# A change to a kernel

A Trainium2 kernel in Tile. Each change is traced through the code before it is run; then its result is given, and at the end why.

## The reference

~~~python
import numpy as np
import jax
import jax.numpy as jnp
def _softmax(x, axis=-1):
    return jax.nn.softmax(x, axis=axis)
def _gelu(x):
    return jax.nn.gelu(x, approximate=True)
def _silu(x):
    return jax.nn.silu(x)
def _sigmoid(x):
    return jax.nn.sigmoid(x)
def _layernorm(x, axis=-1, eps=1e-05):
    m = jnp.mean(x, axis=axis, keepdims=True)
    v = jnp.var(x, axis=axis, keepdims=True)
    return (x - m) / jnp.sqrt(v + eps)
def _scatter_add(tgt, idx, src, axis=0):
    return tgt.at[idx].add(src)
def _segment_sum(src, seg, n):
    return jax.ops.segment_sum(src, seg, n)
kernel_name = 'mk_macaron_d1_jaxref_r8_2f255a'
def setup_inputs(seed: int=0):
    np.random.seed(seed)
    _w = jnp.asarray
    def _L0_attn_setup():
        import jax, jax.numpy as jnp
        import numpy as np
        D_INNER = 256
        D_STATE = 16
        key = jax.random.key(seed)
        k1, k2 = jax.random.split(key)
        B, L = (4, 256)
        x = jax.random.normal(k1, (B, L, D_INNER), dtype=jnp.float32)
        A_init = jnp.arange(1, D_STATE + 1, dtype=jnp.float32)
        A_log = jnp.log(jnp.broadcast_to(A_init[None, :], (D_INNER, D_STATE)))
        D = jnp.ones((D_INNER,), dtype=jnp.float32)
        fan_in = D_INNER
        bound = 1.0 / np.sqrt(fan_in)
        W_xproj = jax.random.uniform(k2, (D_INNER + 2 * D_STATE, D_INNER), minval=-bound, maxval=bound, dtype=jnp.float32)
        return {'x': x, 'A_log': A_log, 'D': D, 'W_xproj': W_xproj}
    _L0_attn_in = _L0_attn_setup()
    def _L0_ffn_setup():
        import jax, jax.numpy as jnp
        import numpy as np
        E, TOPK, H, I, NSH = (8, 2, 256, 640, 2)
        B, S = (2, 128)
        key = jax.random.key(seed)
        ks = jax.random.split(key, 8)
        sc = 0.02
        return {'x': jax.random.normal(ks[0], (B, S, H), dtype=jnp.float32), 'w_router': jax.random.normal(ks[1], (E, H), dtype=jnp.float32), 'wg': jax.random.normal(ks[2], (E, I, H), dtype=jnp.float32) * sc, 'wu': jax.random.normal(ks[3], (E, I, H), dtype=jnp.float32) * sc, 'wd': jax.random.normal(ks[4], (E, H, I), dtype=jnp.float32) * sc, 'sg': jax.random.normal(ks[5], (NSH, I, H), dtype=jnp.float32) * sc, 'su': jax.random.normal(ks[6], (NSH, I, H), dtype=jnp.float32) * sc, 'sd': jax.random.normal(ks[7], (NSH, H, I), dtype=jnp.float32) * sc}
    _L0_ffn_in = _L0_ffn_setup()
    _d = {'L0_attn_x': _L0_attn_in['x'], 'L0_attn_A_log': _L0_attn_in['A_log'], 'L0_attn_D': _L0_attn_in['D'], 'L0_attn_W_xproj': _L0_attn_in['W_xproj'], 'L0_ffn_w_router': _L0_ffn_in['w_router'], 'L0_ffn_wg': _L0_ffn_in['wg'], 'L0_ffn_wu': _L0_ffn_in['wu'], 'L0_ffn_wd': _L0_ffn_in['wd'], 'L0_ffn_sg': _L0_ffn_in['sg'], 'L0_ffn_su': _L0_ffn_in['su'], 'L0_ffn_sd': _L0_ffn_in['sd']}
    _x0 = _d['L0_attn_x']
    _d['L0_attn_x'] = jax.random.normal(jax.random.fold_in(jax.random.key(seed), 1), (4, 256, 256), dtype=_x0.dtype)
    del _x0
    return _d
def reference(L0_attn_x, L0_attn_A_log, L0_attn_D, L0_attn_W_xproj, L0_ffn_w_router, L0_ffn_wg, L0_ffn_wu, L0_ffn_wd, L0_ffn_sg, L0_ffn_su, L0_ffn_sd):
    def _L0_attn_ref(x, A_log, D, W_xproj):
        import jax, jax.numpy as jnp
        import numpy as np
        D_INNER = 256
        D_STATE = 16
        Bsz, L, Dm = x.shape
        N = A_log.shape[1]
        x_proj = jnp.einsum('bld,ed->ble', x, W_xproj)
        dt = jax.nn.softplus(x_proj[..., :Dm])
        B_ssm = x_proj[..., Dm:Dm + N]
        C_ssm = x_proj[..., Dm + N:]
        A = -jnp.exp(A_log)
        def step(h, inp):
            x_t, dt_t, B_t, C_t = inp
            A_bar = jnp.exp(dt_t[..., None] * A)
            B_bar = dt_t[..., None] * B_t[:, None, :]
            h = A_bar * h + B_bar * x_t[..., None]
            y_t = jnp.einsum('bdn,bn->bd', h, C_t) + D * x_t
            return (h, y_t)
        xs = (jnp.swapaxes(x, 0, 1), jnp.swapaxes(dt, 0, 1), jnp.swapaxes(B_ssm, 0, 1), jnp.swapaxes(C_ssm, 0, 1))
        h0 = jnp.zeros((Bsz, Dm, N), dtype=x.dtype)
        _, ys = jax.lax.scan(step, h0, xs)
        return jnp.swapaxes(ys, 0, 1)
    def _L0_ffn_ref(x, w_router, wg, wu, wd, sg, su, sd):
        import jax, jax.numpy as jnp
        import numpy as np
        E, TOPK, H, I, NSH = (8, 2, 256, 640, 2)
        B, S = (2, 128)
        b, s, h = x.shape
        xt = x.reshape(-1, h)
        T = xt.shape[0]
        logits = jnp.einsum('th,eh->te', xt.astype(jnp.float32), w_router.astype(jnp.float32))
        scores = jax.nn.sigmoid(logits)
        topk_w, topk_i = jax.lax.top_k(scores, TOPK)
        topk_w = topk_w / jnp.sum(topk_w, axis=-1, keepdims=True)
        comb = jnp.zeros((T, E), dtype=xt.dtype)
        comb = comb.at[jnp.arange(T)[:, None], topk_i].add(topk_w.astype(xt.dtype))
        gate = jax.nn.silu(jnp.einsum('th,eih->tei', xt, wg))
        up = jnp.einsum('th,eih->tei', xt, wu)
        expert_out = jnp.einsum('tei,ehi->teh', gate * up, wd)
        out = jnp.einsum('te,teh->th', comb, expert_out)
        sgate = jax.nn.silu(jnp.einsum('th,jih->tji', xt, sg))
        sup = jnp.einsum('th,jih->tji', xt, su)
        out = out + jnp.einsum('tji,jhi->th', sgate * sup, sd)
        return out.reshape(b, s, h)
    x = L0_attn_x
    x = x + 0.5 * _L0_ffn_ref(_layernorm(x, axis=-1), L0_ffn_w_router, L0_ffn_wg, L0_ffn_wu, L0_ffn_wd, L0_ffn_sg, L0_ffn_su, L0_ffn_sd)
    x = x + _L0_attn_ref(_layernorm(x, axis=-1), L0_attn_A_log, L0_attn_D, L0_attn_W_xproj)
    x = x + 0.5 * _L0_ffn_ref(_layernorm(x, axis=-1), L0_ffn_w_router, L0_ffn_wg, L0_ffn_wu, L0_ffn_wd, L0_ffn_sg, L0_ffn_su, L0_ffn_sd)
    return x
_drawn_inputs = setup_inputs
def setup_inputs(seed=0):
    import zlib
    import numpy as np
    out = dict(_drawn_inputs(seed))
    spreads = {'L0_attn_D': (1.0, 0.2)}
    factors = {'L0_ffn_w_router': 4.585, 'L0_ffn_wg': 3.966, 'L0_ffn_wu': 3.882, 'L0_ffn_wd': 3.939}
    for name, (base, spread) in spreads.items():
        noise = np.random.default_rng([zlib.crc32(name.encode()), seed]).standard_normal(out[name].shape)
        drawn = base * np.exp(spread * noise) if base else spread * noise
        out[name] = jnp.asarray(drawn.astype(out[name].dtype))
    for name, factor in factors.items():
        out[name] = (out[name] * factor).astype(out[name].dtype)
    return out
~~~

## The kernel

This version passes the check below.

~~~python
from contextlib import ExitStack
import concourse.bass as bass
import concourse.tile as tile
from concourse import mybir
from concourse.masks import make_identity
from concourse._compat import with_exitstack
F32 = mybir.dt.float32
F16 = mybir.dt.float16
I32 = mybir.dt.int32
AF = mybir.ActivationFunctionType
ALU = mybir.AluOpType
AX = mybir.AxisListType
PSUM = bass.MemoryType.PSUM
DRAM = bass.MemoryType.DRAM
P = 128
T = 1024
H = 256
E = 8
NSH = 2
I = 640
NI = I // P
G2 = 2 * I
NB = 4
NT = T // P
NS = 16
NBLK = (2 * T) // P + E - 1
ROW = 2 * H
SX = 2.0 ** 11
SW = 2.0 ** 8
SH = 2.0 ** 4
SGU = 1.0 / (SX * SW)
SHU = SH * SGU
SY = 0.5 / (SH * SW)
LMIN = -87.25
DPRE = 5
PLO = ((6, 0), (7, 0), (8, 0), (7, 1))
LNACT = ()
BIG = 1.5 * P * 2.0 ** 23
S1N = 2
FIRST = (11, 4)
WIN = (40, 17, 17)
AHEAD = 4
FRONT = 2
LAG = 2
RGU = 6
DS = 3, (3, 4)
DW = 1, (2, 2)
SB = (2, 3, 1, 1)
HB = 3
BB = 3
NAB = 2
NUSUAL = 20
ALIAS = {"kv": "r_gt", "hotb": "r_eq", "bs": "r_pr", "mp": "r_gt", "nbk": "r_gt"}
CHUNKS = ((0, 256), (512, 256), (1024, 128))
PASSES = ((0, 0), (0, 1), (1, 0))
def _drain(g):
    for _ in g:
        pass
def _interleave(*gens):
    live = [[g, n, 0] for g, n in gens]
    while live:
        best = min(live, key=lambda s: s[2] / s[1])
        try:
            next(best[0])
            best[2] += 1
        except StopIteration:
            live.remove(best)
@with_exitstack
def kernel_body(ctx: ExitStack, tc: tile.TileContext, x, wgu, wd, wr, wx, alog, dvec, out):
    nc = tc.nc
    pool = lambda name, bufs, **kw: ctx.enter_context(tc.tile_pool(name=name, bufs=bufs, **kw))
    cp = pool("const", 1)
    wp = pool("weights", 1)
    xtp = pool("xT", 2)
    sm = pool("small", 2)
    dp = pool("dram", 1, space=DRAM)
    w_s = wp.tile([P, NSH, 3, 2, G2], F16, name="w_s")
    w_r = wp.tile([P, E, 3, 2, G2], F16, name="w_r")
    xa = cp.tile([P, NT, H], F32, name="xa")
    x_t = x.rearrange("b (t p) h -> p (b t) h", p=P)
    out_r = out.rearrange("b l h -> (b l) h")
    def region(i):
        return w_s[:, i] if i < NSH else w_r[:, i - NSH]
    def load_expert(i, last):
        e = E + i if i < NSH else i - NSH
        raws = []
        for n, src in enumerate((wgu[e, :, 0], wgu[e, :, 1], wd[e].rearrange("p c h -> p (c h)"))):
            if i == NSH + E - 1:
                for h in (0, I):
                    raw = last.tile([P, I], F32, tag="raw", name=f"raw{n}{h}", bufs=2)
                    nc.sync.dma_start(raw, src[:, h:h + I])
                    raws.append((n, h, I, raw))
            else:
                raw = region(i + 1)[:, n].rearrange("p a c -> p (a c)").bitcast(F32)
                nc.sync.dma_start(raw, src)
                raws.append((n, 0, G2, raw))
        return raws
    def split_expert(i, raws):
        dst = region(i)
        for n, c, w, raw in raws:
            hi, lo = dst[:, n, 0, c:c + w], dst[:, n, 1, c:c + w]
            if (i, n) in PLO:
                nc.scalar.activation(raw, raw, AF.Copy, scale=SW)
                nc.scalar.activation(hi, raw, AF.Copy)
                nc.gpsimd.tensor_tensor(lo, raw, hi, ALU.subtract)
                yield
                continue
            if n == 2 or n == 1 and i >= NSH and i % 2:
                nc.gpsimd.tensor_scalar(hi, raw, SW, 1.0, ALU.mult, ALU.mult)
            else:
                nc.scalar.activation(hi, raw, AF.Copy, scale=SW)
            nc.vector.scalar_tensor_tensor(lo, raw, SW, hi, ALU.mult, ALU.subtract)
            yield
    wr_sb = cp.tile([P, 2, E], F32, name="wr_sb")
    nc.sync.dma_start(xa[:, 0:2], x_t[:, 0:2])
    nc.sync.dma_start(xa[:, 2:4], x_t[:, 2:4])
    nc.sync.dma_start(wr_sb, wr)
    nc.sync.dma_start(xa[:, 4:NT], x_t[:, 4:NT])
    a_neg = cp.tile([P, 2, NS], F32, name="a_neg")
    nc.sync.dma_start(a_neg, alog)
    id32 = cp.tile([P, P], F32, name="id32")
    make_identity(nc, id32)
    id16 = cp.tile([P, P], F16, name="id16")
    nc.vector.tensor_copy(id16, id32)
    mhalf = cp.tile([P, 2], F32, name="mhalf")
    nc.vector.memset(mhalf, -0.5)
    ones16 = cp.tile([P, P], F16, name="ones16")
    nc.vector.memset(ones16, 1.0)
    tri16 = cp.tile([P, P], F16, name="tri16")
    nc.gpsimd.memset(tri16, -1.0)
    nc.gpsimd.affine_select(out=tri16, in_=tri16, compare_op=ALU.is_ge, fill=0.0, base=0,
                            pattern=[[-1, P]], channel_multiplier=1)
    low = cp.tile([P, E, E], F16, name="low")
    nc.gpsimd.memset(low, 0.0)
    nc.gpsimd.affine_select(out=low, in_=low, compare_op=ALU.is_ge, fill=1.0, base=0,
                            pattern=[[-1, E], [1, E]], channel_multiplier=0)
    def iota(shape, pattern, base, mult, name):
        t = cp.tile(shape, F32, name=name)
        nc.gpsimd.iota(t, pattern, base=base, channel_multiplier=mult, allow_small_or_imprecise_dtypes=True)
        return t
    k128 = iota([P, E], [[P, E]], 0, 0, "k128")
    jblk = iota([P, NBLK], [[P, NBLK]], 0, 0, "jblk")
    tok1 = iota([P, 2, NT], [[0, 2], [P, NT]], 1, 1, "tok1")
    dump = iota([P, 1], [[0, 1]], T, 1, "dump")
    row = cp.tile([P, P], F16, name="row")
    nc.gpsimd.iota(row, [[-1, P]], base=0, channel_multiplier=0, allow_small_or_imprecise_dtypes=True)
    chain = cp.tile([P, E * NT], F16, name="chain")
    nc.vector.memset(chain, 1.0)
    nc.vector.memset(chain.rearrange("p (e t) -> p e t", t=NT)[:, :, 0:1], 0.0)
    ones8 = cp.tile([P, E], F32, name="ones8")
    nc.vector.memset(ones8, 1.0)
    vals = cp.tile([P, 2, NT, E], F32, name="vals")
    xs = [dp.tile([T, ROW], F16, name=f"xs{f}") for f in range(2)]
    acc = [dp.tile([T + P, H], F32, name=f"acc{f}") for f in range(2)]
    bc_d = [dp.tile([2 * NS, 256], F32, name=f"bc_d{b}") for b in range(NB)]
    def layernorm(b, tg, scale=1.0):
        xn = sm.tile([P, 2, H], F32, tag="xn", name=f"xn_{tg}{b}", bufs=1)
        st = sm.tile([P, 2, 6], F32, tag="lnst", name=f"lnst_{tg}{b}")
        mv = sm.tile([P, 2, 2], F32, tag="lnmv", name=f"lnmv_{tg}{b}")
        rs = sm.tile([P, 2], F32, tag="lnrs", name=f"lnrs_{tg}{b}")
        for i in range(2):
            nc.vector.bn_stats(st[:, i], xa[:, 2 * b + i])
            nc.vector.bn_aggr(mv[:, i], st[:, i])
        nc.vector.tensor_scalar(rs, mv[:, :, 1], 1e-5, scale ** -2, ALU.add, ALU.mult)
        nc.gpsimd.tensor_tensor(rs, rs, mhalf, ALU.pow)
        if tg in LNACT:
            nb = sm.tile([P, 2], F32, tag="lnnb", name=f"lnnb_{tg}{b}")
            nc.vector.scalar_tensor_tensor(nb, mv[:, :, 0], -1.0, rs, ALU.mult, ALU.mult)
            for i in range(2):
                nc.scalar.activation(xn[:, i], xa[:, 2 * b + i], AF.Identity, bias=nb[:, i:i + 1],
                                     scale=rs[:, i:i + 1])
            return xn
        for i in range(2):
            nc.vector.tensor_scalar(xn[:, i], xa[:, 2 * b + i], mv[:, i, 0:1], rs[:, i:i + 1],
                                    ALU.subtract, ALU.mult)
        return xn
    def transpose32(bank, xn, tg, b):
        pt = bank(f"pt32_{tg}{b}")
        for k in range(2):
            for i in range(2):
                nc.tensor.transpose(pt[:, k * 256 + i * P:k * 256 + (i + 1) * P],
                                    xn[:, i, k * P:(k + 1) * P], id32)
        xnT = sm.tile([P, 2, 256], F32, tag="xnT", name=f"xnT_{tg}{b}")
        nc.scalar.activation(xnT.rearrange("p k l -> p (k l)"), pt, AF.Copy)
        return xnT
    def split_tokens(rows, xn):
        for i in range(2):
            nc.scalar.activation(rows[:, i, 0:H], xn[:, i], AF.Copy)
            nc.gpsimd.tensor_tensor(rows[:, i, H:2 * H], xn[:, i], rows[:, i, 0:H], ALU.subtract)
    def shared_xT(bank, rows, tg, b):
        pt = bank(f"pt16_{tg}{b}", F16, 1024)
        for hl in range(2):
            for k in range(2):
                for i in range(2):
                    o = (hl * 2 + k) * 256 + i * P
                    c = hl * H + k * P
                    nc.tensor.transpose(pt[:, o:o + P], rows[:, i, c:c + P], id16)
        xT = xtp.tile([P, 2, 2, 256], F16, tag="xT", name=f"xT_{tg}{b}")
        nc.scalar.activation(xT.rearrange("p a k l -> p (a k l)"), pt, AF.Copy)
        return xT
    def logits(lg, o, xnT):
        for i in range(2):
            for k in range(2):
                nc.tensor.matmul(lg[:, o + i * E:o + (i + 1) * E], xnT[:, k, i * P:(i + 1) * P], wr_sb[:, k],
                                 start=k == 0, stop=k == 1)
    def routing(rp, f):
        new = lambda shape, s, dt: rp.tile(shape, dt, tag=f"q_{s}", name=f"{s}{f}", bufs=1)
        q = {"cum": new([P, NT, E] if f else [P, E * NT], "cum", F16), "sel": new([P, 2, NT, E], "sel", F16),
             "kk": new([P, 2, NT], "kk", F32), "val": new([P, 2, NT, 3], "val", F16),
             "nrf": new([P, 2, NT], "nrf", F16)}
        if f:
            nc.vector.memset(q["cum"][:, NT - 1], 0.0)
            q["last"] = q["cum"][:, NT - 1]
        else:
            q["last"] = q["cum"].rearrange("p (e t) -> p e t", t=NT)[:, :, NT - 1]
        nc.vector.tensor_copy(q["val"][:, :, :, 0], tok1)
        return q
    def route(rp, bank, lg, q, f, t0, nt):
        nm = lambda s: f"{s}_{f}_{t0}"
        tmp = lambda shape, s, dt=F32: rp.tile(shape, dt, tag=f"r_{s}", name=nm(s), bufs=1)
        N = nt * E
        t1 = t0 + nt
        flat = lambda a: a.rearrange("p t e -> p (t e)")
        ex = tmp([P, N], "ex")
        nc.vector.tensor_scalar(ex, lg[:, :N], LMIN * SX, None, ALU.max)
        nc.scalar.activation(ex, ex, AF.Exp, scale=-1.0 / SX)
        nc.vector.tensor_scalar(ex, ex, 1.0, None, ALU.add)
        sc = vals[:, 1, t0:t1]
        nc.vector.reciprocal(flat(sc), ex)
        full = [P, nt, E, E]
        gt = tmp(full, "gt", F16)
        eq = tmp(full, "eq", F16)
        sj = sc[:, :, None, :].to_broadcast(full)
        se = sc[:, :, :, None].to_broadcast(full)
        nc.vector.tensor_tensor(gt, sj, se, ALU.is_gt)
        nc.vector.tensor_tensor(eq, sj, se, ALU.is_equal)
        nc.vector.tensor_tensor(eq, eq, low[:, None].to_broadcast(full), ALU.mult)
        nc.vector.tensor_tensor(gt, gt, eq, ALU.add)
        rank = tmp([P, nt, E], "rank")
        nc.vector.tensor_reduce(rank, gt, AX.X, ALU.add)
        cum = q["cum"]
        pos = bank(nm("pos"))
        if nt == NT:
            sel16 = tmp([P, N], "sel16", F16)
            nc.vector.tensor_scalar(sel16.rearrange("p (e t) -> p t e", t=NT), rank, 1.5, None, ALU.is_lt)
            nc.vector.tensor_tensor_scan(cum, chain, sel16, 0.0, ALU.mult, ALU.add)
            inc = cum
            out = vals[:, 0].rearrange("p t e -> p e t")
            res = pos[:, :N].rearrange("p (e t) -> p e t", t=NT)
        else:
            sel16 = tmp([P, N], "sel16", F16)
            nc.vector.tensor_scalar(sel16, flat(rank), 1.5, None, ALU.is_lt)
            for i in range(t0, t1):
                nc.vector.tensor_tensor(cum[:, i], cum[:, (i or NT) - 1], sel16[:, (i - t0) * E:(i - t0 + 1) * E],
                                        ALU.add)
            inc = flat(cum[:, t0:t1])
            out = flat(vals[:, 0, t0:t1])
            res = pos[:, :N]
        nc.tensor.matmul(pos[:, :N], tri16, sel16, start=True, stop=False)
        nc.tensor.matmul(pos[:, :N], ones16, inc, start=False, stop=True)
        sel = q["sel"][:, :, t0:t1]
        for a in range(2):
            nc.vector.tensor_scalar(sel[:, a], rank, float(a), None, ALU.is_equal)
        nc.vector.tensor_copy(out, res)
        pr = tmp([P, 2, 2, N], "pr")
        full = [P, 2, 2, N]
        nc.vector.tensor_tensor(
            pr, sel.rearrange("p a t e -> p a (t e)")[:, None].to_broadcast(full),
            vals[:, :, t0:t1].rearrange("p q t e -> p q (t e)")[:, :, None].to_broadcast(full), ALU.mult)
        red = tmp([P, 2, 2, nt], "red")
        nc.vector.tensor_reduce(red.rearrange("p q a t -> p (q a t)"),
                                pr.rearrange("p q a (t e) -> p (q a t) e", e=E), AX.X, ALU.add)
        kr = tmp([P, 2, nt], "kr")
        nrf = q["nrf"][:, :, t0:t1]
        nc.vector.tensor_scalar(kr, red[:, 0], 0.25 - P / 2, BIG, ALU.add, ALU.add)
        nc.vector.scalar_tensor_tensor(nrf, kr, BIG, red[:, 0], ALU.subtract, ALU.subtract)
        nc.vector.tensor_tensor(q["kk"][:, :, t0:t1], red[:, 0], nrf, ALU.add)
        den = tmp([P, nt], "den")
        nc.vector.tensor_tensor(den, red[:, 1, 0], red[:, 1, 1], ALU.add)
        nc.vector.reciprocal(den, den)
        wt = tmp([P, 2, nt], "wt")
        nc.vector.scalar_tensor_tensor(wt, red[:, 1], SX, den[:, None].to_broadcast([P, 2, nt]),
                                       ALU.mult, ALU.mult)
        nc.vector.tensor_copy(q["val"][:, :, t0:t1, 1], wt)
        nc.vector.tensor_tensor(q["val"][:, :, t0:t1, 2], wt, q["val"][:, :, t0:t1, 1], ALU.subtract)
    def finalize(rp, bank, q, f):
        nm = lambda s: f"{s}_{f}"
        new = lambda shape, s, dt=F32: sm.tile(shape, dt, tag=f"z_{s}", name=nm(s), bufs=1)
        tmp = lambda shape, s, dt=F32: rp.tile(shape, dt, tag=ALIAS.get(s, f"z_{s}"), name=nm(s), bufs=1)
        cnt = bank(nm("cnt"))
        nc.tensor.matmul(cnt[:, :E], ones16, q["last"], start=True, stop=True)
        hots = []
        for a in range(2):
            hot = rp.tile([P, NT, P], F16, tag="hh", name=nm(f"hot{a}"), bufs=HB)
            full = [P, NT, P]
            nc.vector.tensor_tensor(hot, row[:, None].to_broadcast(full),
                                    q["nrf"][:, a].unsqueeze(2).to_broadcast(full), ALU.is_equal)
            hots.append(hot)
        nbk = tmp([P, E, E], "nbk")
        nc.vector.tensor_tensor(nbk, cnt[:, :E].unsqueeze(2).to_broadcast([P, E, E]),
                                k128[:, None, :].to_broadcast([P, E, E]), ALU.is_gt)
        nb = tmp([P, E], "nb")
        nc.vector.tensor_reduce(nb, nbk, AX.X, ALU.add)
        end = tmp([P, E], "end")
        nc.vector.tensor_tensor_scan(end, ones8, nb, 0.0, ALU.mult, ALU.add)
        nc.vector.tensor_tensor(nb, end, nb, ALU.subtract)
        bs = tmp([P, 2 * NT, E], "bs")
        nc.vector.tensor_tensor(bs, q["sel"].rearrange("p a t e -> p (a t) e"),
                                nb[:, None].to_broadcast([P, 2 * NT, E]), ALU.mult)
        bk = tmp([P, 2 * NT], "bk")
        nc.vector.tensor_reduce(bk, bs, AX.X, ALU.add)
        nc.vector.scalar_tensor_tensor(bk, bk, float(P), q["kk"].rearrange("p a t -> p (a t)"), ALU.mult, ALU.add)
        hot = tmp([P, 2 * NT, NBLK], "hotb", F16)
        full = [P, 2 * NT, NBLK]
        nc.vector.tensor_tensor(hot, bk.unsqueeze(2).to_broadcast(full), jblk[:, None].to_broadcast(full),
                                ALU.is_equal)
        full = [P, 2 * NT, 3, NBLK]
        kv = tmp(full, "kv", F16)
        nc.vector.tensor_tensor(kv, hot[:, :, None].to_broadcast(full),
                                q["val"].rearrange("p a t c -> p (a t) c").unsqueeze(3).to_broadcast(full),
                                ALU.mult)
        pm = bank(nm("pm"))
        for i in range(2 * NT):
            nc.tensor.matmul(pm[:, :3 * NBLK], hots[i // NT][:, i % NT],
                             kv[:, i].rearrange("p c j -> p (c j)"), start=i == 0, stop=i == 2 * NT - 1)
        le = tmp([1, NBLK, E], "le")
        nc.vector.scalar_tensor_tensor(le, end[0:1, None, :].to_broadcast([1, NBLK, E]), float(P),
                                       jblk[0:1, :, None].to_broadcast([1, NBLK, E]), ALU.mult, ALU.is_le)
        bef = tmp([1, NBLK], "bef")
        nc.vector.tensor_reduce(bef, le, AX.X, ALU.add)
        be = new([1, NBLK], "be", I32)
        nc.vector.tensor_scalar(be, bef, float(E - 1), None, ALU.min)
        mp = tmp([P, 3, NBLK], "mp")
        nc.vector.tensor_copy(mp.rearrange("p c j -> p (c j)"), pm[:, :3 * NBLK])
        src = new([P, NBLK], "src", I32)
        nc.vector.tensor_scalar(src, mp[:, 0], -1.0, 0.0, ALU.add, ALU.max)
        wt = new([P, NBLK], "wt")
        nc.vector.tensor_tensor(wt, mp[:, 1], mp[:, 2], ALU.add)
        nc.vector.tensor_scalar(wt, wt, SY / SX, None, ALU.mult)
        pad = tmp([P, NBLK], "pad")
        nc.vector.tensor_scalar(pad, mp[:, 0], 0.5, dump, ALU.is_lt, ALU.mult)
        dst = new([P, NBLK], "dst", I32)
        nc.vector.tensor_tensor(dst, pad, src, ALU.add)
        used = new([1, 1], "used", I32)
        nc.vector.tensor_copy(used, end[0:1, E - 1:E])
        return be, src, dst, wt, used
    def block_load(rp, bank, plan, f, j):
        xb = rp.tile([P, ROW], F16, tag="xb", name=f"xb_{f}{j}", bufs=4)
        nc.gpsimd.indirect_dma_start(xb, None, xs[f][:, :], bass.IndirectOffsetOnAxis(plan[1][:, j:j + 1], 0))
        return xb
    def block_front(rp, plan, f, j, xb):
        xbT = rp.tile([P, 4, P], F16, tag="xbT", name=f"xbT_{f}{j}", bufs=3)
        nc.sync.dma_start_transpose(xbT, xb)
        return xbT
    def block_up(rp, bank, f, j, ev, xbT, hs, c):
        c0, w = CHUNKS[c]
        gu = bank("gu", f"gu_{f}{j}{c}")
        n = 0
        for k in range(2):
            for xi, wi in PASSES:
                nc.tensor.matmul(gu[:, :2 * w], xbT[:, xi * 2 + k],
                                 w_r[:, bass.ds(ev, 1), k, wi, c0:c0 + 2 * w],
                                 start=n == 0, stop=n == 5)
                n += 1
        sg = rp.tile([P, 256], F32, tag="sg", name=f"sg_{f}{j}{c}")
        nc.scalar.activation(sg[:, :w], gu[:, :w], AF.Silu, scale=SGU)
        nc.vector.scalar_tensor_tensor(sg[:, :w], gu[:, w:2 * w], SHU, sg[:, :w], ALU.mult, ALU.mult)
        hi, lo = (hs[:, q * I + c0 // 2:q * I + c0 // 2 + w] for q in range(2))
        nc.scalar.activation(hi, sg[:, :w], AF.Copy)
        nc.vector.tensor_tensor(lo, sg[:, :w], hi, ALU.subtract)
    def block_turn(rp, f, j, hs):
        hT = rp.tile([P, 2 * NI, P], F16, tag="hT", name=f"hT_{f}{j}", bufs=3)
        nc.sync.dma_start_transpose(hT, hs)
        return hT
    def block_down(rp, bank, plan, f, j, ev, hT):
        py = bank("y", f"py_{f}{j}")
        for c in range(NI):
            nc.tensor.matmul(py, hT[:, c], w_r[:, bass.ds(ev, 1), 2, :, c * H:(c + 1) * H],
                             start=c == 0, stop=False)
            nc.tensor.matmul(py[:, :H], hT[:, NI + c], w_r[:, bass.ds(ev, 1), 2, 0, c * H:(c + 1) * H],
                             start=False, stop=c == NI - 1)
        yo = rp.tile([P, H], F32, tag="yo", name=f"yo_{f}{j}")
        nc.scalar.activation(yo, py[:, :H], AF.Copy, scale=plan[3][:, j:j + 1])
        nc.vector.scalar_tensor_tensor(yo, py[:, H:], plan[3][:, j:j + 1], yo, ALU.mult, ALU.add)
        nc.gpsimd.indirect_dma_start(acc[f][:, :], bass.IndirectOffsetOnAxis(plan[2][:, j:j + 1], 0), yo, None,
                                     compute_op=ALU.add)
    def preload(plan, f):
        x2 = sm.tile([P, FRONT, ROW], F16, tag="xn", name=f"xb_{f}", bufs=1)
        t2 = sm.tile([P, FRONT, 4, P], F16, tag="xnT", name=f"xbT_{f}")
        for j in range(FRONT):
            nc.gpsimd.indirect_dma_start(x2[:, j], None, xs[f][:, :],
                                         bass.IndirectOffsetOnAxis(plan[1][:, j:j + 1], 0))
            nc.sync.dma_start_transpose(t2[:, j], x2[:, j])
        return {j: t2[:, j] for j in range(FRONT)}
    def run_blocks(plan, f, j0, j1, pre):
        with tc.tile_pool(name=f"rps{f}_{j0}", bufs=1, space=PSUM) as rps, \
                tc.tile_pool(name=f"routed{f}_{j0}", bufs=2) as rp:
            nbuf = {"gu": RGU, "y": 8 - RGU}
            bank = lambda tag, name, dt=F32, w=512: rps.tile([P, w], dt, tag=tag, name=name, bufs=nbuf[tag])
            xb = {j: block_load(rp, bank, plan, f, j) for j in range(j0 + len(pre), min(j0 + AHEAD, j1))}
            xbT = dict(pre) or {j: block_front(rp, plan, f, j, xb.pop(j)) for j in range(j0, min(j0 + FRONT, j1))}
            ev, hT = {}, {}
            for j in range(j0, j1 + LAG):
                if j < j1:
                    ev[j] = nc.tensor.value_load(plan[0][0:1, j:j + 1], min_val=0, max_val=E - 1)
                    hs = rp.tile([P, 2 * I], F16, tag="hs", name=f"hs_{f}{j}")
                    for c in range(3):
                        block_up(rp, bank, f, j, ev[j], xbT[j], hs, c)
                    hT[j] = block_turn(rp, f, j, hs)
                if j + FRONT < j1:
                    xbT[j + FRONT] = block_front(rp, plan, f, j + FRONT, xb.pop(j + FRONT))
                if j + AHEAD < j1:
                    xb[j + AHEAD] = block_load(rp, bank, plan, f, j + AHEAD)
                if j - LAG >= j0:
                    block_down(rp, bank, plan, f, j - LAG, ev.pop(j - LAG), hT.pop(j - LAG))
    def routed(plan, f, pre):
        run_blocks(plan, f, 0, NUSUAL, pre)
        used = nc.values_load(plan[4][0:1, 0:1], min_val=2 * T // P, max_val=NBLK)
        with tc.If(used > NUSUAL):
            run_blocks(plan, f, NUSUAL, NBLK, {})
    def shared_ffn(sh, gub, yb, xT, f, b, tanh, depth, bufs):
        def up(s, c):
            gu = gub(f"sgu_{f}{b}{s}{c}")
            blk = min(c // 2, 2)
            w = CHUNKS[blk][1]
            go = CHUNKS[blk][0] + (c - 2 * blk) * P
            for q, o in enumerate((go, go + w)):
                n = 0
                for k in range(2):
                    for xi, wi in PASSES:
                        nc.tensor.matmul(gu[:, q * 256:(q + 1) * 256], w_s[:, s, k, wi, o:o + P],
                                         xT[:, xi, k], start=n == 0, stop=n == 5)
                        n += 1
            th = sh.tile([P, 256], F32, tag="sth", name=f"sth_{f}{b}{s}{c}", bufs=bufs[0])
            if tanh:
                nc.scalar.activation(th, gu[:, :256], AF.Tanh, scale=0.5 * SGU)
                nc.vector.scalar_tensor_tensor(th, th, 1.0, gu[:, :256], ALU.add, ALU.mult)
                nc.vector.scalar_tensor_tensor(th, th, 0.5 * SGU * SHU, gu[:, 256:], ALU.mult, ALU.mult)
            else:
                nc.scalar.activation(th, gu[:, :256], AF.Silu, scale=SGU)
                nc.vector.scalar_tensor_tensor(th, gu[:, 256:], SHU, th, ALU.mult, ALU.mult)
            hT = sh.tile([P, 2, 256], F16, tag="shT", name=f"shT_{f}{b}{s}{c}", bufs=bufs[1])
            nc.scalar.activation(hT[:, 0], th, AF.Copy)
            nc.gpsimd.tensor_tensor(hT[:, 1], th, hT[:, 0], ALU.subtract)
            return hT
        py = yb(f"spy_{f}{b}")
        def down(s, c, hT):
            for i in range(2):
                for n, (hi, wi) in enumerate(PASSES):
                    nc.tensor.matmul(py[:, i * H:(i + 1) * H], hT[:, hi, i * P:(i + 1) * P],
                                     w_s[:, s, 2, wi, c * H:(c + 1) * H],
                                     start=s == 0 and c == 0 and i == 0 and n == 0,
                                     stop=s == NSH - 1 and c == NI - 1 and n == 2, skip_group_check=True)
        pend = []
        for s in range(NSH):
            for c in range(NI):
                pend.append((s, c, up(s, c)))
                if len(pend) > depth:
                    down(*pend.pop(0))
                yield
        for args in pend:
            down(*args)
        xv = xa[:, 2 * b:2 * b + 2].rearrange("p t h -> p (t h)")
        nc.vector.scalar_tensor_tensor(xv, py, SY, xv, ALU.mult, ALU.add)
        yield
    def ssm_pre(ap, bank, gub, dtxb, b):
        xn = layernorm(b, "s")
        xnT = transpose32(bank, xn, "s", b)
        yield
        pb = bank(f"pb_{b}")
        for k in range(2):
            nc.tensor.matmul(pb[:2 * NS, :256], wx_sb[:, k, H:], xnT[:, k], start=k == 0, stop=k == 1)
        bc = ap.tile([2 * NS, 256], F32, tag="r_pr", name=f"bc_{b}", bufs=1)
        nc.vector.tensor_copy(bc, pb[:2 * NS, :256])
        nc.sync.dma_start(bc_d[b], bc)
        yield
        pd = bank(f"pd_{b}")
        for m in range(2):
            for k in range(2):
                nc.tensor.matmul(pd[:, m * 256:(m + 1) * 256], wx_sb[:, k, m * P:(m + 1) * P], xnT[:, k],
                                 start=k == 0, stop=k == 1)
        dt = ap.tile([P, 2, 256], F32, tag="dt", name=f"dt_{b}")
        dtf = dt.rearrange("p m l -> p (m l)")
        nc.scalar.activation(dtf, pd, AF.Abs)
        nc.scalar.activation(dtf, dtf, AF.Exp, scale=-1.0)
        nc.scalar.activation(dtf, dtf, AF.Ln, bias=1.0)
        nc.vector.scalar_tensor_tensor(dtf, pd, 0.0, dtf, ALU.max, ALU.add)
        yield
        dtx = dtxb(f"dtx_{b}")
        nc.vector.tensor_tensor(dtx, dtf, xnT.rearrange("p m l -> p (m l)"), ALU.mult)
        return dt, dtx, xnT
    def ssm_slices(ap, abb, py, b, dt, dtx, xnT):
        def head(n):
            bb = ap.tile([P, 256], F32, tag="bb", name=f"bb_{b}{n}", bufs=BB)
            cb = ap.tile([P, 256], F32, tag="cb", name=f"cb_{b}{n}", bufs=BB)
            nc.sync.dma_start(bb, bc_d[b][n:n + 1].to_broadcast([P, 256]))
            nc.sync.dma_start(cb, bc_d[b][NS + n:NS + n + 1].to_broadcast([P, 256]))
            ab = abb[n % len(abb)]
            for m in range(2):
                nc.scalar.activation(ab[:, m * 256 + 1:(m + 1) * 256], dt[:, m, 1:], AF.Exp,
                                     scale=a_neg[:, m, n:n + 1])
            hh = ap.tile([P, 2, 256], F32, tag="hh", name=f"hh_{b}{n}", bufs=HB)
            nc.vector.tensor_tensor(hh, dtx.rearrange("p (m l) -> p m l", m=2),
                                    bb[:, None].to_broadcast([P, 2, 256]), ALU.mult)
            return hh, cb, ab
        for m in range(2):
            nc.scalar.activation(xnT[:, m], xnT[:, m], AF.Copy, scale=d_sb[:, m:m + 1])
        nc.tensor.matmul(py, id32, xnT.rearrange("p m l -> p (m l)"), start=True, stop=False)
        nxt = head(0)
        for n in range(NS):
            hh, cb, ab = nxt
            if n + 1 < NS:
                nxt = head(n + 1)
            hf = hh.rearrange("p m l -> p (m l)")
            nc.vector.tensor_tensor_scan(hf, ab, hf, 0.0, ALU.mult, ALU.add)
            nc.gpsimd.tensor_tensor(hh, hh, cb[:, None].to_broadcast([P, 2, 256]), ALU.mult)
            nc.tensor.matmul(py, id32, hf, start=False, stop=n == NS - 1)
            yield
    def ssm_post(ap, bank, py, b):
        yT = ap.tile([P, 2, 256], F32, tag="io", name=f"yT_{b}", bufs=1)
        nc.scalar.activation(yT.rearrange("p m l -> p (m l)"), py, AF.Copy)
        pt = bank(f"pty_{b}")
        for i in range(2):
            for m in range(2):
                nc.tensor.transpose(pt[:, i * 256 + m * P:i * 256 + (m + 1) * P],
                                    yT[:, m, i * P:(i + 1) * P], id32)
        xv = xa[:, 2 * b:2 * b + 2].rearrange("p t h -> p (t h)")
        nc.vector.tensor_tensor(xv, pt, xv, ALU.add)
    xT1 = {}
    with tc.tile_pool(name="aps", bufs=1, space=PSUM) as aps, tc.tile_pool(name="stage", bufs=1) as stp:
        mk = lambda tag, bufs: (lambda name, dt=F32, w=512: aps.tile([P, w], dt, tag=tag, name=name, bufs=bufs))
        bank, gub, yb, rbank = mk("t", SB[0]), mk("gu", SB[1]), mk("y", SB[2]), mk("r", SB[3])
        lg = mk("lg", 1)("lg_0")
        rows = stp.tile([P, NT, ROW], F16, name="rows0")
        q0 = routing(stp, 0)
        raws = {}
        plans = []
        pres = []
        zero = stp.tile([P, P], F32, name="zero")
        nc.gpsimd.memset(zero, 0.0)
        xn = layernorm(0, "f0", SX)
        split_tokens(rows[:, 0:2], xn)
        nc.sync.dma_start(xs[0][0:2 * P].rearrange("(t p) c -> p t c", p=P), rows[:, 0:2])
        xT1[0] = shared_xT(bank, rows[:, 0:2], "f0", 0)
        for i in range(NSH + E):
            raws[i] = load_expert(i, stp)
        wx_sb = cp.tile([P, 2, H + 2 * NS], F32, name="wx_sb")
        nc.sync.dma_start(wx_sb, wx)
        d_sb = cp.tile([P, 2], F32, name="d_sb")
        nc.sync.dma_start(d_sb, dvec)
        nc.sync.dma_start(acc[0].rearrange("(p j) (g h) -> p (j g) h", p=P, g=2),
                          zero[:, None, :].to_broadcast([P, 2 * NT + 2, P]))
        nc.sync.dma_start(acc[1][T:T + P].rearrange("p (g h) -> p g h", g=2),
                          zero[:, None, :].to_broadcast([P, 2, P]))
        def dispatch0():
            logits(lg, 0, transpose32(bank, xn, "f0", 0))
            yield
            for b in range(1, NB):
                xb = layernorm(b, "f0", SX)
                split_tokens(rows[:, 2 * b:2 * b + 2], xb)
                nc.sync.dma_start(xs[0][2 * b * P:(2 * b + 2) * P].rearrange("(t p) c -> p t c", p=P),
                                  rows[:, 2 * b:2 * b + 2])
                logits(lg, 2 * b * E, transpose32(bank, xb, "f0", b))
                yield
            route(stp, rbank, lg, q0, 0, 0, NT)
            nc.scalar.activation(a_neg, a_neg, AF.Exp)
            nc.gpsimd.tensor_scalar(a_neg, a_neg, -1.0, 1.0, ALU.mult, ALU.mult)
            yield
            plans.append(finalize(stp, rbank, q0, 0))
            pres.append(preload(plans[0], 0))
            yield
        def s1():
            for b in range(S1N):
                if b:
                    xT1[b] = shared_xT(bank, rows[:, 2 * b:2 * b + 2], "f0", b)
                yield from shared_ffn(stp, gub, yb, xT1[b], 0, b, False, *DS)
            for b in range(S1N, NB):
                xT1[b] = shared_xT(bank, rows[:, 2 * b:2 * b + 2], "f0", b)
            yield
        def splits():
            for i in range(NSH + E):
                yield from split_expert(i, raws[i])
        d0 = dispatch0()
        for _ in range(DPRE):
            next(d0)
        sp = splits()
        for _ in range(3):
            next(sp)
        _interleave((s1(), S1N * 11), (d0, 1000), (sp, 30))
    routed(plans[0], 0, pres[0])
    with tc.tile_pool(name="cps", bufs=1, space=PSUM) as cps, tc.tile_pool(name="ssm", bufs=2) as ap:
        mk = lambda tag, bufs: (lambda name, dt=F32, w=512: cps.tile([P, w], dt, tag=tag, name=name, bufs=bufs))
        bank, gub, yb, pyb, dtxb = mk("t", 1), mk("gu", 2), mk("y", 1), mk("py", 1), mk("dtx", 1)
        pbank, rbank = mk("p", 1), mk("r", 1)
        abb = [ap.tile([P, 512], F32, name=f"ab{i}", bufs=1) for i in range(NAB)]
        for ab in abb:
            nc.vector.memset(ab.rearrange("p (m l) -> p m l", m=2)[:, :, 0:1], 0.0)
        q1 = routing(ap, 1)
        state = {}
        def combine(b):
            ra = ap.tile([P, 2, H], F32, tag="io", name=f"ra_{b}", bufs=1)
            nc.sync.dma_start(ra, acc[0][2 * b * P:(2 * b + 2) * P].rearrange("(t p) h -> p t h", p=P))
            xv = xa[:, 2 * b:2 * b + 2]
            nc.vector.tensor_tensor(xv, ra, xv, ALU.add)
        def pre(b):
            combine(b)
            yield
            state[b] = yield from ssm_pre(ap, pbank, gub, dtxb, b)
        def slices(b):
            py = pyb(f"ppy_{b}")
            yield from ssm_slices(ap, abb, py, b, *state[b])
            ssm_post(ap, bank, py, b)
            yield
        def prep(b):
            xn = layernorm(b, "f1", SX)
            xnT = transpose32(bank, xn, "f1", b)
            rows = ap.tile([P, 2, ROW], F16, tag="rows", name=f"rows1_{b}", bufs=1)
            lg = rbank(f"lg_1{b}")
            logits(lg, 0, xnT)
            split_tokens(rows, xn)
            yield
            xT1[b] = shared_xT(bank, rows, "f1", b)
            yield
            nc.sync.dma_start(xs[1][2 * b * P:(2 * b + 2) * P].rearrange("(t p) c -> p t c", p=P), rows)
            route(ap, bank, lg, q1, 1, 2 * b, 2)
            if b == NB - 1:
                plans.append(finalize(ap, bank, q1, 1))
                pres.append(preload(plans[1], 1))
            yield
        def s2(b):
            if b < 0:
                yield from shared_ffn(ap, gub, yb, xT1[NB + b], 0, NB + b, True, *DW)
            else:
                yield from prep(b)
                yield from shared_ffn(ap, gub, yb, xT1[b], 1, b, True, *DW)
                nc.sync.dma_start(acc[1][2 * b * P:(2 * b + 2) * P].rearrange("(t p) h -> p t h", p=P),
                                    xa[:, 2 * b:2 * b + 2])
                yield
        early = [s2(b) for b in range(S1N - NB, -1)]
        def ahead():
            for g in early:
                yield from g
        _interleave((ahead(), FIRST[0]), (pre(0), FIRST[1]))
        for b in range(NB):
            def chain(b=b):
                yield from slices(b)
            gens = [(chain(), WIN[1]), (s2(b - 1), WIN[2])]
            if b + 1 < NB:
                gens.insert(0, (pre(b + 1), WIN[0]))
            _interleave(*gens)
        _drain(s2(NB - 1))
    routed(plans[1], 1, pres[1])
    nc.sync.dma_start(out_r.rearrange("(p r) h -> p (r h)", p=P), acc[1][0:T].rearrange("(p r) h -> p (r h)", p=P))
def _layout(inputs):
    import numpy as np
    g = {k[3:]: np.asarray(v) for k, v in inputs.items()}
    wg = np.concatenate([g["ffn_wg"], g["ffn_sg"]]).transpose(0, 2, 1)
    wu = np.concatenate([g["ffn_wu"], g["ffn_su"]]).transpose(0, 2, 1)
    parts = []
    for c0, w in CHUNKS:
        parts += [wg[:, :, c0 // 2:c0 // 2 + w], wu[:, :, c0 // 2:c0 // 2 + w]]
    wgu = np.concatenate(parts, axis=2).reshape(E + NSH, 2, P, G2).transpose(0, 2, 1, 3)
    wd = np.concatenate([g["ffn_wd"], g["ffn_sd"]]).transpose(0, 2, 1)
    wd = wd.reshape(E + NSH, NI, P, H).transpose(0, 2, 1, 3)
    halves = lambda a: a.reshape((2, P) + a.shape[1:]).swapaxes(0, 1)
    arrays = {
        "x": g["attn_x"],
        "wgu": wgu,
        "wd": wd,
        "wr": halves(g["ffn_w_router"].T),
        "wx": halves(g["attn_W_xproj"].T),
        "alog": halves(g["attn_A_log"]),
        "dvec": halves(g["attn_D"]),
    }
    return {k: np.ascontiguousarray(v) for k, v in arrays.items()}
def build(arrays):
    import concourse.bacc as bacc
    nc = bacc.Bacc("TRN2", target_bir_lowering=False, num_devices=1)
    args = [nc.dram_tensor(k, a.shape, mybir.dt.from_np(a.dtype), kind="ExternalInput").ap()
            for k, a in arrays.items()]
    args.append(nc.dram_tensor("out", (NB, 256, H), F32, kind="ExternalOutput").ap())
    with tile.TileContext(nc, schedule_with_timeline_sim=True) as tc:
        kernel_body(tc, *args)
    return nc
def kernel(**inputs):
    from concourse.bass_utils import run_bass_kernel_spmd
    arrays = _layout(inputs)
    nc = build(arrays)
    r = run_bass_kernel_spmd(nc, [arrays], core_ids=[0])
    return r.results[0]["out"]
~~~

## The check

Each version is built for the chip and then run in the instruction-level simulator with its race detector on. The run must end, and the outputs must be finite and agree with the reference within bounds. A version can fail by a data race, a semaphore race, a deadlock, NaN or inf, wrong values, a read of memory that it has not written, or a refusal by the build. The simulator fills memory that was never written with NaN and refuses most reads of bytes that still belong to an earlier tile. Tile gives a tile its slot at its first write; tiles of one tag take their slots in the order in which the code first writes them, while other ready work may be reordered; a deadlock over slots is found when the kernel is built.

## Change 1, to the kernel above

~~~diff
--- before.py
+++ after.py
@@ -33,7 +33,7 @@
 SY = 0.5 / (SH * SW)
 LMIN = -87.25
 DPRE = 5
-PLO = ((6, 0), (7, 0), (8, 0), (7, 1))
+PLO = ((6,0),(7,0),(8,0),(7,1))
 LNACT = ()
 BIG = 1.5 * P * 2.0 ** 23
 S1N = 2
@@ -83,22 +83,19 @@
         return w_s[:, i] if i < NSH else w_r[:, i - NSH]
     def load_expert(i, last):
         e = E + i if i < NSH else i - NSH
-        raws = []
-        for n, src in enumerate((wgu[e, :, 0], wgu[e, :, 1], wd[e].rearrange("p c h -> p (c h)"))):
-            if i == NSH + E - 1:
-                for h in (0, I):
-                    raw = last.tile([P, I], F32, tag="raw", name=f"raw{n}{h}", bufs=2)
-                    nc.sync.dma_start(raw, src[:, h:h + I])
-                    raws.append((n, h, I, raw))
-            else:
-                raw = region(i + 1)[:, n].rearrange("p a c -> p (a c)").bitcast(F32)
-                nc.sync.dma_start(raw, src)
-                raws.append((n, 0, G2, raw))
+        srcs = wgu[e, :, 0], wgu[e, :, 1], wd[e].rearrange("p c h -> p (c h)")
+        view = lambda j, n: region(j)[:, n].rearrange("p a c -> p (a c)").bitcast(F32)
+        if i < NSH + E - 1:
+            raws = [view(i + 1, n) for n in range(3)]
+        else:
+            raws = [view(i, 1), view(i, 2), last.tile([P, G2], F32, name="raw")]
+        for n in (2, 0, 1) if i == NSH + E - 1 else range(3):
+            nc.sync.dma_start(raws[n], srcs[n])
         return raws
     def split_expert(i, raws):
         dst = region(i)
-        for n, c, w, raw in raws:
-            hi, lo = dst[:, n, 0, c:c + w], dst[:, n, 1, c:c + w]
+        for n, raw in enumerate(raws):
+            hi, lo = dst[:, n, 0], dst[:, n, 1]
             if (i, n) in PLO:
                 nc.scalar.activation(raw, raw, AF.Copy, scale=SW)
                 nc.scalar.activation(hi, raw, AF.Copy)
@@ -414,10 +411,10 @@
                 if j - LAG >= j0:
                     block_down(rp, bank, plan, f, j - LAG, ev.pop(j - LAG), hT.pop(j - LAG))
     def routed(plan, f, pre):
-        run_blocks(plan, f, 0, NUSUAL, pre)
         used = nc.values_load(plan[4][0:1, 0:1], min_val=2 * T // P, max_val=NBLK)
         with tc.If(used > NUSUAL):
             run_blocks(plan, f, NUSUAL, NBLK, {})
+        run_blocks(plan, f, 0, NUSUAL, pre)
     def shared_ffn(sh, gub, yb, xT, f, b, tanh, depth, bufs):
         def up(s, c):
             gu = gub(f"sgu_{f}{b}{s}{c}")
~~~

### Trace

1. The hunks, in order.
 - `PLO` only loses its spaces. The tuple is the same.
 - `load_expert` changes where raw weights land. For i below 9 they still go to `region(i+1)`. For i = 9 (`NSH + E - 1`), n = 0 goes to `view(9, 1)`, n = 1 to `view(9, 2)`, and n = 2 to a new `[P, G2]` F32 tile from `stp`. The six half loads through tag `raw` (bufs=2) are gone, and the order of the last three loads is 2, 0, 1.
 - `split_expert` walks `enumerate(raws)` and takes whole `dst[:, n, 0]` and `dst[:, n, 1]` rows.
 - `routed` runs the `tc.If` with blocks 20 to 22 before blocks 0 to 19. It touches the `rps`/`routed` pools, `acc[f]`, `xs[f]` and the plan tiles.

2. `PLO`: `(i, n) in PLO` tests four equal pairs, (6,0), (7,0), (8,0) and (7,1). Nothing changes in the built kernel.

3. Shapes of the new views. `region(j)[:, n]` is [128, 2, 1280] F16, which is 2 × 1280 × 2 = 5120 bytes per partition. Flattened and bitcast to F32 it is [128, 1280]. The sources are `wgu[e, :, 0]`, [128, 1280], and `wd[e]` flattened, 5 × 256 = 1280. They agree. In the split, `hi` is [128, 1280] F16 and `raw` is [128, 1280] F32. These are the operands that the old code used for i < 9 with c = 0 and w = G2, on the same engines and all in SBUF.

4. Space. The old tag `raw` held 2 slots × 640 × 4 = 5120 bytes. The new tile is 1280 × 4 = 5120 bytes in one slot (`stp` has bufs=1). The total does not grow.

5. Do the last expert's own splits run in a safe order? `split_expert(9, ...)` has `dst = region(9)`.
 - n = 0 reads `view(9, 1)` and writes `region(9)[0]`. They are disjoint.
 - n = 1 reads `view(9, 2)` and writes `region(9)[1]`, whose raw was consumed in n = 0.
 - n = 2 reads the separate tile and writes `region(9)[2]`, whose raw was consumed in n = 1.
 Within expert 9 the shifting works.

6. Who else holds bytes of `region(9)`? For i = 8, `raws = [view(i + 1, n) for n in range(3)]` gives `view(9, 0)`, `view(9, 1)` and `view(9, 2)`. So expert index 8 (routed expert 6) stages its raw n = 1 in `view(9, 1)` and its raw n = 2 in `view(9, 2)`. Those are exactly the two destinations of the new loads for i = 9. The question is whether `split_expert(8, ...)` reads them before the i = 9 loads.

7. Code order of loads and splits. The loads are traced by an eager loop, `for i in range(NSH + E): raws[i] = load_expert(i, stp)`. The splits are in the generator `splits()`, which is created as `sp = splits()` after that loop and first advanced by `next(sp)` later still. By hand:
 - i = 0: loads into `region(1)`.
 - i = 4: loads into `region(5)`.
 - i = 8: loads into `region(9)[0]`, `[1]`, `[2]`.
 - i = 9: load n = 2 into `raw`, then `wgu[7, :, 0]` into `view(9, 1)`, then `wgu[7, :, 1]` into `view(9, 2)`.
 - Only then `split_expert(0)`, and much later `split_expert(8)`.
 Every split follows every load in code order.

8. Can the dependency tracking rescue the old data? Tile orders accesses by the sequence in which they are traced. The i = 9 load of `view(9, 1)` is a write after the i = 8 load's write, so it waits for that DMA. The read in `split_expert(8)`, n = 1, comes after both writes and waits for the later one. The i = 9 load has no edge that makes it wait for `split_expert(8)`, since that read has not yet been traced. Expert 8's bytes are therefore overwritten before they are read, on every schedule. No unordered pair appears: write, write, read are all chained.

9. Why did the earlier chain work? Raw i lies in `region(i+1)`, and the only later writer of `region(i+1)` is `split_expert(i+1)`, traced after `split_expert(i)`. The last expert used tag `raw` with two slots, whose third and later loads waited for a slot to be released. That wait protected only the `raw` slots, and no `w_r` bytes depended on it.

10. What `split_expert(8)` produces now.
 - n = 0 reads `view(9, 0)`, untouched, which holds `wgu[6, :, 0]`: right. The in-place scale of (8, 0) stays inside that view.
 - n = 1 reads `view(9, 1)`, which holds `wgu[7, :, 0]` in place of `wgu[6, :, 1]`.
 - n = 2 reads `view(9, 2)`, which holds `wgu[7, :, 1]` in place of `wd[6]`.
 Neither (8, 1) nor (8, 2) is in `PLO`, so neither raw is altered in place, and `split_expert(9)` still gets right values.

11. Is the result finite and large enough to see? All these weights are normal draws times 0.02 and about 3.9, so near 0.08. Times 256 they are about 20, inside F16. No NaN and no overflow follows. Routed expert 6 has half its gate/up contraction and the whole of its down matrix replaced by unrelated numbers. With 2 of 8 experts per token, roughly a quarter of the 1024 tokens use it, in both FFN layers. Gate and up values are of order 1, and the down sum over 640 terms is of order 1 as well, so after the 0.5 and the routing weight the error is several tenths.

12. `routed`: does the moved `If` break anything? `plan[4]` is written by `finalize`, before either call. The `If` body passes `{}`, so it loads its own `xb` and `xbT`; `pre` tiles in `sm` were written by `preload` earlier and are read after. Both `run_blocks` calls close their PSUM pools (6 + 2 = 8 banks) before the next opens. The accumulating DMAs into `acc[f]` stay traced one after another, and adding blocks 20 to 22 first changes only the order of sums. The Trainium skill's DMA page asks that an accumulate wait for earlier accesses of the same bytes; Tile's semaphores carry those waits in either order. No fault here.

13. Could a cycle form at the new loads? The `raw` tile has its own slot with no earlier holder, and the two `view(9, ...)` loads wait only for earlier DMAs. No load waits for a split, so nothing closes a loop.

14. Weighing. The build has no visible reason to refuse the kernel, accesses are ordered, and the run should end. The one fault is certain on every schedule: `view(9, 1)` and `view(9, 2)` are reloaded before `split_expert(8)` reads them. The forecast is finite outputs that disagree with the reference.

Verdict before the run: it gives wrong values (chance of passing: 3 in 100).

### Result

The version gave wrong values.

~~~text
output 0 (4, 256, 256): relative error 2.263e-01 (under 2e-2 is asked for); farthest at (0, 24, 24): -8.706160545349121 for 8.257171630859375
~~~

## Trying a fix

Steps 6 to 8 and 10 found it: `view(9, 1)` and `view(9, 2)` are reloaded before `split_expert(8)` reads them. The message's finite 2.263e-01 fits; -8.706160545349121 for 8.257171630859375 at (0, 24, 24) exceeds step 11's several tenths, likely through later layers.

~~~diff
--- before.py
+++ after.py
@@ -540,5 +540,5 @@
         nc.sync.dma_start(xs[0][0:2 * P].rearrange("(t p) c -> p t c", p=P), rows[:, 0:2])
         xT1[0] = shared_xT(bank, rows[:, 0:2], "f0", 0)
-        for i in range(NSH + E):
+        for i in range(NSH + E - 1):
             raws[i] = load_expert(i, stp)
         wx_sb = cp.tile([P, 2, H + 2 * NS], F32, name="wx_sb")
@@ -577,4 +577,6 @@
         def splits():
             for i in range(NSH + E):
+                if i == NSH + E - 1:
+                    raws[i] = load_expert(i, stp)
                 yield from split_expert(i, raws[i])
         d0 = dispatch0()
~~~

The last `load_expert` call is now traced after all of `split_expert(8)`, so its two region loads wait for the reads of expert 8's raw data and precede `split_expert(9)`. The staging views and the 5120-byte `raw` tile stay as the change made them. The new risk is a later wait on the sync queue, but every edge still points forward in code order. A second fault in the moved `If` is the remaining doubt, since the farthest error is large. Chance of passing: 88 in 100.

The patched version passed the check.

The run confirms that tracing the last expert's loads after `split_expert(8)` gives values within bounds; the patched version was not run on a chip. The patch cures the fault and keeps the new staging. It also traces the n = 2 load later, although its separate tile did not need that; that load could stay in the eager loop's place. The moved `tc.If` passed only together with the rest.

## Why change 1 failed

Tile orders accesses to the same bytes as they are traced, so the cause lies in the code: a load that reuses a staging view must be traced after the reads of what the view holds. In the passing kernel the last expert's raw weights went to the separate tag `raw`, which touches no `w_r` bytes, so the eager loop could trace every load ahead of `splits()`. A chip would execute the same ordered program and give the same wrong weights (not run).

The trace in hindsight. The forecast of wrong values was right. Steps 6 to 8 decided it.

Step 9 is false in "the only later writer of `region(i+1)` is `split_expert(i+1)`". For the four `PLO` pairs, `split_expert(i)` itself writes there through `nc.scalar.activation(raw, raw, AF.Copy, scale=SW)`. For example, (6, 0) writes `region(7)[:, 0]`. The conclusion stands, since that write belongs to the same split.

Step 11's "several tenths" was an estimate of the error in one layer's output. The farthest element is off by about 16.96, and no run shows how the error grew to that. The finite result bears out its statement that no NaN follows. No second fault showed: the patched version keeps the moved `tc.If` and passes.

To carry over. When a staging load is redirected into bytes that already stage another item, check that the earlier item's read is traced before the new load. Tile orders accesses as traced, so an early overwrite becomes a well-ordered wrong value.
